# Re-staggered recurrent step: the GRU tail of each slot-attention step moved into the following step's body on VectorE and ScalarE

A Trainium2 kernel in raw Bass, reviewed for correctness before it was run.

## The reference

~~~python
import numpy as np
import jax
import jax.numpy as jnp
def _softmax(x, axis=-1):
    return jax.nn.softmax(x, axis=axis)
def _gelu(x):
    return jax.nn.gelu(x, approximate=True)
def _silu(x):
    return jax.nn.silu(x)
def _sigmoid(x):
    return jax.nn.sigmoid(x)
def _layernorm(x, axis=-1, eps=1e-05):
    m = jnp.mean(x, axis=axis, keepdims=True)
    v = jnp.var(x, axis=axis, keepdims=True)
    return (x - m) / jnp.sqrt(v + eps)
def _scatter_add(tgt, idx, src, axis=0):
    return tgt.at[idx].add(src)
def _segment_sum(src, seg, n):
    return jax.ops.segment_sum(src, seg, n)
kernel_name = 'mk_xattn_ffn_d1_seqx_r8_72af74'
def setup_inputs(seed: int=0):
    np.random.seed(seed)
    _w = jnp.asarray
    def _rec_inputs():
        import jax
        import jax.numpy as jnp
        _rk = jax.random.key(seed)
        x = -9.806e-05 + 1 * jax.random.normal(jax.random.fold_in(_rk, 1), (4, 512, 128), jnp.float32)
        _lenS = 512 - jax.random.randint(jax.random.fold_in(_rk, 7), (4,), 0, max(1, 512 // 4) + 1, jnp.int32)
        _lenS2 = 77 - jax.random.randint(jax.random.fold_in(_rk, 8), (4,), 0, max(1, 77 // 4) + 1, jnp.int32)
        _ctx_1024P = jax.random.normal(jax.random.fold_in(_rk, 11), (4, 16, 128), jnp.float32)
        _ctx_1024c = jax.random.dirichlet(jax.random.fold_in(_rk, 511), 0.3 * jnp.ones((16,), jnp.float32), (4, 77))
        _ctx_1024t = jnp.einsum('bsk,bkd->bsd', _ctx_1024c, _ctx_1024P)
        _ctx_1024t = _ctx_1024t * jax.lax.rsqrt(jnp.mean(jnp.square(_ctx_1024t)) + 1e-12) * 0.953939
        ctx_1024 = -1.52775e-05 + 0.999936 * (_ctx_1024t + 0.3 * jax.random.normal(jax.random.fold_in(_rk, 611), (4, 77, 128), jnp.float32))
        return (x, ctx_1024)
    x, ctx_1024 = _rec_inputs()
    def _L0_xattn_setup():
        import jax, jax.numpy as jnp
        import numpy as np
        D = 128
        NUM_ITERS = 3
        EPS = 1e-06
        SCALE = D ** (-0.5)
        def rmsnorm(x, w, eps=EPS):
            return x * jax.lax.rsqrt(jnp.mean(x * x, axis=-1, keepdims=True) + eps) * w
        def gru_cell(x, h, wih, whh, bih, bhh):
            gx = x @ wih.T + bih
            gh = h @ whh.T + bhh
            xr, xz, xn = jnp.split(gx, 3, axis=-1)
            hr, hz, hn = jnp.split(gh, 3, axis=-1)
            r = jax.nn.sigmoid(xr + hr)
            z = jax.nn.sigmoid(xz + hz)
            n = jnp.tanh(xn + r * hn)
            return (1.0 - z) * n + z * h
        key = jax.random.key(seed)
        ks = jax.random.split(key, 8)
        B, K, M, d = (8, 64, 512, D)
        w_std = d ** (-0.5)
        return {'slots': jax.random.normal(ks[0], (B, K, d), jnp.float32), 'P': jax.random.normal(ks[1], (B, M, d), jnp.float32), 'Wq': jax.random.normal(ks[2], (d, d), jnp.float32) * w_std, 'Wk': jax.random.normal(ks[3], (d, d), jnp.float32) * w_std, 'Wv': jax.random.normal(ks[4], (d, d), jnp.float32) * w_std, 'gru_wih': jax.random.normal(ks[5], (3 * d, d), jnp.float32) * w_std, 'gru_whh': jax.random.normal(ks[6], (3 * d, d), jnp.float32) * w_std, 'gru_bih': jnp.zeros((3 * d,), jnp.float32), 'gru_bhh': jnp.zeros((3 * d,), jnp.float32), 'slot_norm_w': jnp.ones((d,), jnp.float32), 'input_norm_w': jnp.ones((d,), jnp.float32)}
    _L0_xattn_all = _L0_xattn_setup()
    _L0_xattn_in = {k: v for k, v in _L0_xattn_all.items() if k in ('Wq', 'Wk', 'Wv', 'gru_wih', 'gru_whh', 'gru_bih', 'gru_bhh', 'slot_norm_w', 'input_norm_w')}
    del _L0_xattn_all
    def _L0_ffn_setup():
        import jax, jax.numpy as jnp
        import numpy as np
        TOP_K = 2
        def _gelu(x):
            return jax.nn.gelu(x, approximate=False)
        key = jax.random.key(seed)
        ks = jax.random.split(key, 6)
        B, S, D, F, E = (2, 256, 128, 256, 8)
        sc_g = 1.0 / np.sqrt(D)
        def xav(k, shape, fan_in, fan_out):
            lim = np.sqrt(6.0 / (fan_in + fan_out))
            return jax.random.uniform(k, shape, jnp.float32, -lim, lim)
        return {'x': jax.random.normal(ks[0], (B, S, D), jnp.float32), 'Wg': xav(ks[1], (D, E), D, E), 'Wu': xav(ks[2], (E, D, F), D, F), 'Wd': xav(ks[3], (E, F, D), F, D), 'W1': xav(ks[4], (D, F), D, F), 'W2': xav(ks[5], (F, D), F, D)}
    _L0_ffn_all = _L0_ffn_setup()
    _L0_ffn_in = {k: v for k, v in _L0_ffn_all.items() if k in ('Wg', 'Wu', 'Wd', 'W1', 'W2')}
    del _L0_ffn_all
    return {'x': x, 'ctx_1024': ctx_1024, 'L0_xattn_Wq': _L0_xattn_in['Wq'], 'L0_xattn_Wk': _L0_xattn_in['Wk'], 'L0_xattn_Wv': _L0_xattn_in['Wv'], 'L0_xattn_gru_wih': _L0_xattn_in['gru_wih'], 'L0_xattn_gru_whh': _L0_xattn_in['gru_whh'], 'L0_xattn_gru_bih': _L0_xattn_in['gru_bih'], 'L0_xattn_gru_bhh': _L0_xattn_in['gru_bhh'], 'L0_xattn_slot_norm_w': _L0_xattn_in['slot_norm_w'], 'L0_xattn_input_norm_w': _L0_xattn_in['input_norm_w'], 'L0_ffn_Wg': _L0_ffn_in['Wg'], 'L0_ffn_Wu': _L0_ffn_in['Wu'], 'L0_ffn_Wd': _L0_ffn_in['Wd'], 'L0_ffn_W1': _L0_ffn_in['W1'], 'L0_ffn_W2': _L0_ffn_in['W2']}
def reference(x, ctx_1024, L0_xattn_Wq, L0_xattn_Wk, L0_xattn_Wv, L0_xattn_gru_wih, L0_xattn_gru_whh, L0_xattn_gru_bih, L0_xattn_gru_bhh, L0_xattn_slot_norm_w, L0_xattn_input_norm_w, L0_ffn_Wg, L0_ffn_Wu, L0_ffn_Wd, L0_ffn_W1, L0_ffn_W2):
    import jax
    import jax.numpy as jnp
    def _L0_xattn_ref(slots, P, Wq, Wk, Wv, gru_wih, gru_whh, gru_bih, gru_bhh, slot_norm_w, input_norm_w):
        import jax, jax.numpy as jnp
        import numpy as np
        D = 128
        NUM_ITERS = 3
        EPS = 1e-06
        SCALE = D ** (-0.5)
        def rmsnorm(x, w, eps=EPS):
            return x * jax.lax.rsqrt(jnp.mean(x * x, axis=-1, keepdims=True) + eps) * w
        def gru_cell(x, h, wih, whh, bih, bhh):
            gx = x @ wih.T + bih
            gh = h @ whh.T + bhh
            xr, xz, xn = jnp.split(gx, 3, axis=-1)
            hr, hz, hn = jnp.split(gh, 3, axis=-1)
            r = jax.nn.sigmoid(xr + hr)
            z = jax.nn.sigmoid(xz + hz)
            n = jnp.tanh(xn + r * hn)
            return (1.0 - z) * n + z * h
        Pn = rmsnorm(P, input_norm_w)
        k_proj = Pn @ Wk.T
        v_proj = Pn @ Wv.T
        for _ in range(NUM_ITERS):
            sn = rmsnorm(slots, slot_norm_w)
            q_proj = sn @ Wq.T
            scores = jnp.einsum('bkd,bmd->bkm', q_proj, k_proj) * SCALE
            attn = jax.nn.softmax(scores, axis=-2)
            attn = attn / (jnp.sum(attn, axis=-1, keepdims=True) + EPS)
            updates = jnp.einsum('bkm,bmd->bkd', attn, v_proj)
            slots = gru_cell(updates, slots, gru_wih, gru_whh, gru_bih, gru_bhh)
        return slots
    def _L0_ffn_ref(x, Wg, Wu, Wd, W1, W2):
        import jax, jax.numpy as jnp
        import numpy as np
        TOP_K = 2
        def _gelu(x):
            return jax.nn.gelu(x, approximate=False)
        B, S, D = x.shape
        E = Wu.shape[0]
        T = B * S
        xt = x.reshape(T, D)
        probs = jax.nn.softmax(xt @ Wg, axis=-1)
        topv, topi = jax.lax.top_k(probs, TOP_K)
        topv = topv / jnp.sum(topv, axis=-1, keepdims=True)
        cw = jnp.zeros((T, E), x.dtype).at[jnp.arange(T)[:, None], topi].set(topv)
        h = _gelu(jnp.einsum('td,edf->tef', xt, Wu))
        y = jnp.einsum('tef,efd->ted', h, Wd)
        moe = jnp.einsum('ted,te->td', y, cw)
        shared = _gelu(xt @ W1) @ W2
        return (shared + moe).reshape(B, S, D)
    x = x + _L0_xattn_ref(_layernorm(x, axis=-1), ctx_1024, L0_xattn_Wq, L0_xattn_Wk, L0_xattn_Wv, L0_xattn_gru_wih, L0_xattn_gru_whh, L0_xattn_gru_bih, L0_xattn_gru_bhh, L0_xattn_slot_norm_w, L0_xattn_input_norm_w)
    x = x + _L0_ffn_ref(_layernorm(x, axis=-1), L0_ffn_Wg, L0_ffn_Wu, L0_ffn_Wd, L0_ffn_W1, L0_ffn_W2)
    return x
_drawn_inputs = setup_inputs
def setup_inputs(seed=0):
    import zlib
    import numpy as np
    out = dict(_drawn_inputs(seed))
    spreads = {'L0_xattn_gru_bih': (0.0, 0.1),
     'L0_xattn_gru_bhh': (0.0, 0.1),
     'L0_xattn_slot_norm_w': (1.0, 0.2),
     'L0_xattn_input_norm_w': (1.0, 0.2)}
    factors = {}
    for name, (base, spread) in spreads.items():
        noise = np.random.default_rng([zlib.crc32(name.encode()), seed]).standard_normal(out[name].shape)
        drawn = base * np.exp(spread * noise) if base else spread * noise
        out[name] = jnp.asarray(drawn.astype(out[name].dtype))
    for name, factor in factors.items():
        out[name] = (out[name] * factor).astype(out[name].dtype)
    return out
~~~

## The kernel before

This version passed the check below.

Parts that the change does not touch are left out, as marked.

~~~python
import concourse.bass as bass
from concourse import mybir
from contextlib import ExitStack
def slot_attention_moe_kernel(nc: bass.Bass, x, ctx_in, Wq, Wk, Wv, Wih, Whh, bih, bhh,
                              slot_w, input_w, Wg, Wu, Wd, W1, W2, out):
    fp32 = mybir.dt.float32
    f32r = mybir.dt.float32r
    ALU = mybir.AluOpType
    ACT = mybir.ActivationFunctionType
    AX = mybir.AxisListType
    B, S, D = x.shape
    M = ctx_in.shape[1]
    E, _, F = Wu.shape
    P = 128
    NT = S // P
    ROUNDS = 3
    STEPS = ROUNDS * B
    LAST = STEPS - B
    SCALE = float(D) ** -0.5
    RMS_EPS, SUM_EPS, LN_EPS = 1e-6, 1e-6, 1e-5
    FH = F // P
    NF = (E + 1) * FH
    NX = E * FH
    GATES = 3 * D
    NQ = 2 * NT
    WCOLS = 2 * NF * P
    WPART = WCOLS // LAST
    LAG = 4
    UPR, GR, HLR = 3, 3, 6
    VLOW = [0, 1, 4, 8, 12, 16]
    GLOW = [f for f in range(NF) if f not in VLOW]
    ctx = ExitStack()
    with ctx:
        def sb(name, shape, dt=fp32):
            return ctx.enter_context(nc.sbuf_tensor(name, shape, dt))
        def sem(name):
            return ctx.enter_context(nc.semaphore(name))
# ... lines 38 to 130 left out
        bank = [ctx.enter_context(nc.psum_tensor(f"bank{i}", [P, S], fp32)) for i in range(8)]
        SMALL, SCORE, RMSB, SUMB, RB, ZB, HNB, XNB = bank
        T, MID, Y = bank[1], bank[2], bank[7]
        UP = [bank[0], bank[3], bank[4]]
        CB = [bank[5], bank[6]]
# ... lines 136 to 172 left out
        def _(sp):
# ... lines 174 to 179 left out
            for b in range(1, B):
                sp.dma_start(x_tok[:, b * NT:(b + 1) * NT, :], x_v[:, b * NT:(b + 1) * NT, :]).then_inc(in_x[b], 16)
            sp.dma_start(w_down[:, 0:FH, :], W2.rearrange("(h f) d -> f h d", f=P)).then_inc(in_ffn, 16)
            sp.dma_start(w_down[:, FH:NF, :], Wd.rearrange("e (h f) d -> f (e h) d", f=P)).then_inc(in_ffn, 16)
            sp.dma_start(wg_sb[:], Wg).then_inc(in_wg, 16)
            for c in range(B):
                sp.wait_ge(y_added, c + 1)
                sp.dma_start(out_v[c], y_out[:, c * NT:(c + 1) * NT, :]).then_inc(out_stored, 16)
            sp.wait_ge(out_stored, 16 * B)
        @block.gpsimd
        def _(pool):
            nc.gpsimd.memset(ident[:], 0.0).then_inc(ident_zeroed, 1)
            pool.wait_ge(ident_zeroed, 1)
            nc.gpsimd.affine_select(out=ident[:], in_=ident[:], compare_op=ALU.not_equal, fill=1.0, base=0,
                                    pattern=[[-1, P]], channel_multiplier=1).then_inc(ident_ready, 1)
            nc.gpsimd.memset(earlier[:], 1.0).then_inc(mask_set, 1)
            pool.wait_ge(mask_set, 1)
            nc.gpsimd.affine_select(out=earlier[:], in_=earlier[:], compare_op=ALU.is_gt, fill=0.0, base=0,
                                    pattern=[[1, E], [-1, E]], channel_multiplier=0).then_inc(mask_ready, 1)
            for padded in (vals_hi[:], vals_lo[:], g_hi[:, 0:2, :], g_lo[:, 0:2, :]):
                nc.gpsimd.memset(padded.bitcast(fp32), 0.0).then_inc(pads_zeroed, 1)
            pool.wait_ge(powers_ready, 1)
            def ln_pow(n, slot):
                pool.wait_ge(ln_var, n + 1)
                nc.gpsimd.tensor_tensor(ln_r[:, slot, :], var_e[:, slot, :], powers[:], ALU.pow).then_inc(ln_rstd, 1)
            def low_half(s, b):
                pool.wait_ge(hi_ready, s + 1)
                nc.gpsimd.tensor_tensor(in_lo[:, b * S:(b + 1) * S], h_t[:, b, :],
                                        in_hi[:, b * S:(b + 1) * S].bitcast(fp32), ALU.subtract).then_inc(lo_ready, 1)
            def vals_low(b):
                pool.wait_ge(pads_zeroed, 4)
                pool.wait_ge(vals_hi_ready, b + 1)
                nc.gpsimd.tensor_tensor(vals_lo[0:M, b, :], vals[:, b % 2, :], vals_hi[0:M, b, :].bitcast(fp32),
                                        ALU.subtract).then_inc(vals_ready, 1)
            def body(k, b, lo):
                on = lambda first, last: lo is None or first <= lo <= last
                if on(1, STEPS):
                    pool.wait_ge(n_act, k)
                    nc.gpsimd.tensor_tensor(diff[:], h_t[:, (b - 1) % B, :], nn[:, (b - 1) % 2, :],
                                            ALU.subtract).then_inc(diff_ready, 1)
                if on(-2, STEPS - 3):
                    pool.wait_ge(rms_arg, k + 3)
                    nc.gpsimd.tensor_tensor(fac[:, 0:NT], stat[:, 0:NT], powers[:], ALU.pow).then_inc(rms_ready, 1)
                if on(1, LAST):
                    part = bass.ds((k - 1) * WPART, WPART)
                    nc.gpsimd.tensor_tensor(w_lo[:, part], w_ffn[:, part], w_hi[:, part].bitcast(fp32),
                                            ALU.subtract).then_inc(w_lo_ready, 1)
                if on(-3, STEPS - 4):
                    low_half(k + 3, (b + 3) % B)
            ln_pow(0, 0)
            ln_pow(1, 1)
            pool.wait_ge(ctx_mean, 1)
            nc.gpsimd.tensor_tensor(ctx_rms[:], ctx_ms[:], powers[0:M, 0:B], ALU.pow).then_inc(ctx_rstd, 1)
            low_half(0, 0)
            body(-2, (-2) % B, -2)
            ln_pow(2, 0)
            vals_low(0)
            vals_low(1)
# ... lines 238 to 241 left out
            body(0, 0, 0)
            with pool.Fori(1, LAST - B + 2, B) as i:
                for j in range(B):
                    body(i + j, (1 + j) % B, None)
            for k in range(LAST + 1, STEPS):
                body(k, k % B, k)
            ln_pow(B, 0)
            body(STEPS, STEPS % B, STEPS)
            def chunk(c, static):
                for f in GLOW:
                    if f == 5 and static != B - 1:
                        ln_pow(B + c + 1, 0)
                    pool.wait_ge(g_hi_ready, NF * c + f + 1)
                    nc.gpsimd.tensor_tensor(g_lo[:, f % HLR, :], gc[:, f % GR, :], g_hi[:, f % HLR, :].bitcast(fp32),
                                            ALU.subtract).then_inc(g_lo_ready, 1)
            chunk(0, 0)
            with pool.Fori(1, B - 1) as c:
# ... lines 259 to 261 left out
        def _(act):
# ... lines 263 to 266 left out
            act.dma_start(gru_nat[:, 3:6, :], Whh.rearrange("(a p) d -> p a d", p=P)).then_inc(in_gru, 16)
            act.dma_start(w_up[:, 0:FH, :], W1.rearrange("d (h f) -> d h f", f=P)).then_inc(in_ffn, 16)
            act.dma_start(w_ffn[:, FH * P:NF * P].rearrange("d (e f) -> d e f", e=E),
                          Wu.rearrange("e d f -> d e f")).then_inc(in_ffn, 16)
            act.wait_ge(ones_ready, 1)
            nc.scalar.activation(warm[:], ones[:], ACT.Exp)
# ... lines 273 to 275 left out
            act.wait_ge(cols_copied, 1)
            nc.scalar.activation(key_w[:], bank[1][:, 0:D], ACT.Copy, scale=cols[:, 7:8]).then_inc(keyw_ready, 1)
            act.wait_ge(gru_turned, 1)
            nc.scalar.activation(wih_t[:], bank[4][:, 0:GATES], ACT.Copy).then_inc(wih_ready, 1)
            def first_slots(b):
                act.wait_ge(ln_turned, b + 1)
                nc.scalar.activation(h_t[:, b, :], bank[6 + b % 2][:], ACT.Copy).then_inc(ln_copied, 1)
            def square(s, b, lo):
                if lo is None or lo >= B:
                    act.wait_ge(h_ready, s - B + 1)
                else:
                    act.wait_ge(ln_copied, s + 1)
                nc.scalar.activation(sq[:, b % 2, :], h_t[:, b, :], ACT.Square).then_inc(sq_ready, 1)
            def high_half(b):
                nc.scalar.activation(in_hi[:, b * S:(b + 1) * S], h_t[:, b, :], ACT.Copy).then_inc(hi_ready, 1)
            def vals_high(b):
# ... lines 292 to 294 left out
                nc.scalar.activation(vals[:, b % 2, :], bank[4 + b % 2][0:M, 0:GATES], ACT.Copy,
                                     scale=ctx_rms[:, b:b + 1]).then_inc(vals_copied, 1)
                nc.scalar.activation(vals_hi[0:M, b, :], bank[4 + b % 2][0:M, 0:GATES], ACT.Copy,
                                     scale=ctx_rms[:, b:b + 1]).then_inc(vals_hi_ready, 1)
            def body(k, b, lo):
                on = lambda first, last: lo is None or first <= lo <= last
                if on(0, STEPS - 1):
                    act.wait_ge(attn_ready, k + 1)
                    nc.scalar.activation(attn_hi[0:M, b % 2, :], attn[:], ACT.Copy).then_inc(attn_hi_ready, 1)
                if on(-1, STEPS - 2):
                    p = (b + 1) % 2
                    act.wait_ge(nmax_ready, k + 2)
                    nc.scalar.activation(expo[:, p, :], score[:, p, :], ACT.Exp, bias=nmax[:, p:p + 1],
                                         scale=ctx_rms[:, (b + 1) % B:(b + 1) % B + 1],
                                         accum_out=esum[:, p:p + 1]).then_inc(exp_ready, 1)
                if on(0, STEPS - 1):
                    act.wait_ge(hn_done, k + 1)
                    nc.scalar.activation(hn[:], HNB[:], ACT.Identity, scale=0.5, bias=half_b[:, 2:3]).then_inc(hn_act, 1)
                    act.wait_ge(r_done, k + 1)
                    nc.scalar.activation(tr[:], RB[:], ACT.Tanh, scale=0.5, bias=half_b[:, 0:1]).then_inc(r_act, 1)
                if on(-3, STEPS - 4):
                    square(k + 3, (b + 3) % B, None if lo is None else lo + 3)
                if on(0, STEPS - 1):
                    act.wait_ge(z_done, k + 1)
                    nc.scalar.activation(tz[:, b % 2, :], ZB[:], ACT.Tanh, scale=0.5, bias=half_b[:, 1:2]).then_inc(z_act, 1)
                if on(-3, STEPS - 4):
                    high_half((b + 3) % B)
                if on(-2, STEPS - 3):
                    act.wait_ge(rms_spread, k + 3)
                    nc.scalar.activation(rms_b[:], RMSB[0:M, :], ACT.Copy).then_inc(rms_copied, 1)
                if on(0, STEPS - 1):
                    act.wait_ge(pre_ready, k + 1)
                    nc.scalar.activation(nn[:, b % 2, :], pre[:], ACT.Tanh, bias=cols[:, 2:3]).then_inc(n_act, 1)
            first_slots(0)
            square(0, 0, 0)
            high_half(0)
            first_slots(1)
            act.wait_ge(gru_turned, 2)
            nc.scalar.activation(whh_hi[:], bank[5][:, 0:GATES], ACT.Copy).then_inc(whh_hi_ready, 1)
            act.wait_ge(in_ctx, 16)
            for b in range(B):
                if b:
                    act.wait_ge(ctx_squared, b)
                nc.scalar.activation(ctx_sq[:], ctx_tok[:, b, :], ACT.Square,
                                     accum_out=ctx_ss[:, b:b + 1]).then_inc(ctx_squared, 1)
            act.wait_ge(valw_done, 1)
            nc.scalar.activation(val_w[:], bank[3][:, 0:GATES], ACT.Copy, scale=cols[:, 7:8]).then_inc(valw_ready, 1)
            body(-2, (-2) % B, -2)
            act.wait_ge(ctx_rstd, 1)
            act.wait_ge(pads_zeroed, 4)
            vals_high(0)
            vals_high(1)
            first_slots(2)
            body(-1, (-1) % B, -1)
            vals_high(2)
            vals_high(3)
            first_slots(3)
            act.wait_ge(bias_ready, 1)
            body(0, 0, 0)
            with act.Fori(1, LAST - B + 2, B) as i:
                for j in range(B):
                    body(i + j, (1 + j) % B, None)
            for k in range(LAST + 1, STEPS):
                body(k, k % B, k)
            def expert_input(b):
                act.wait_ge(ln_turned, B + b + 1)
                nc.scalar.activation(xn_t, MID[:], ACT.Copy).then_inc(ln_copied, 1)
                nc.scalar.activation(in_hi[:, bass.ds(b * S, S)], MID[:], ACT.Copy).then_inc(xn_hi_ready, 1)
            def gap(b):
                act.wait_ge(gap_arg, b + 1)
                nc.scalar.activation(tgap[:], arg[:], ACT.Tanh).then_inc(gap_ready, 1)
            def hidden_high(c, f, wrapped):
                if f >= FH:
                    act.wait_ge(scaled, NX * c + f - FH + 1)
                if f >= HLR or wrapped:
                    act.wait_ge(down_done, NF * c + f - HLR + 1)
                src = gc if f >= FH else g
                nc.scalar.activation(g_hi[:, f % HLR, :], src[:, f % GR, :], ACT.Copy).then_inc(g_hi_ready, 1)
            def copy_y(c):
# ... lines 374 to 401 left out
        def _(dve):
            nc.vector.memset(ones[:], 1.0).then_inc(ones_ready, 1)
            nc.vector.memset(powers[:], -0.5).then_inc(powers_ready, 1)
            nc.vector.memset(fac[:, NT:NQ], 1.0).then_inc(fac_set, 1)
            dve.wait_ge(ident_ready, 1)
            nc.vector.tensor_tensor(sel_sum[:], ident[0:2 * NQ, 0:NQ], ident[0:2 * NQ, NQ:2 * NQ],
                                    ALU.add).then_inc(selsum_ready, 1)
            dve.wait_ge(selsum_ready, 1)
            nc.vector.tensor_copy(sel[:], sel_sum[:].unsqueeze(2).broadcast_to([2 * NQ, NQ, P])).then_inc(sel_ready, 1)
# ... lines 411 to 418 left out
            def ln_args(n, slot):
                dve.wait_ge(ln_mv, NT * (n + 1))
                nc.vector.tensor_scalar(var_e[:, slot, :], mv[:, slot, :, 1], LN_EPS, None, ALU.add).then_inc(ln_var, 1)
            def ln_stat(n, slot, b):
                ln_spread(slot, b)
# ... lines 424 to 426 left out
            def normalise(n, slot, b, turned):
# ... lines 428 to 430 left out
                for j in range(NT):
                    last = nc.vector.tensor_scalar(xn_tok[:, slot, j, :], rows_at(b, j), mv[:, slot, j, 0:1],
                                                   ln_r[:, slot, j:j + 1], ALU.subtract, ALU.mult)
                last.then_inc(ln_scaled, 1)
            dve.wait_ge(in_x[0], 16)
            ln_stat(0, 0, 0)
            dve.wait_ge(cols_done, 1)
            nc.vector.tensor_copy(cols[:], bank[2][:, 0:8]).then_inc(cols_copied, 1)
            normalise(0, 0, 0, None)
            dve.wait_ge(in_x[1], 16)
            ln_stat(1, 1, 1)
            dve.wait_ge(keys_done, 1)
            nc.vector.tensor_scalar(keys[:], bank[0][:, 0:B * M], cols[:, 6:7], SCALE,
                                    ALU.mult, ALU.mult).then_inc(keys_copied, 1)
            dve.wait_ge(keys_copied, 1)
            nc.vector.tensor_copy(keys_hi[:], keys[:]).then_inc(keys_hi_ready, 1)
            dve.wait_ge(keys_hi_ready, 1)
            nc.vector.tensor_tensor(keys_lo[:], keys[:], keys_hi[:].bitcast(fp32), ALU.subtract).then_inc(keys_ready, 1)
            normalise(1, 1, 1, None)
            dve.wait_ge(ctx_squared, B)
            nc.vector.tensor_scalar(ctx_ms[:], ctx_ss[:], 1.0 / D, RMS_EPS, ALU.mult, ALU.add).then_inc(ctx_mean, 1)
            dve.wait_ge(whh_hi_ready, 1)
            nc.vector.tensor_tensor(whh_lo[:], bank[5][:, 0:GATES], whh_hi[:].bitcast(fp32),
                                    ALU.subtract).then_inc(whh_ready, 1)
            def body(k, b, lo):
                on = lambda first, last: lo is None or first <= lo <= last
                if on(0, STEPS - 1):
                    p = b % 2
                    dve.wait_ge(sum_spread, k + 1)
                    nc.vector.scalar_tensor_tensor(attn[:], expo[:, p, :], rsum[:, p:p + 1], SUMB[0:M, :],
                                                   ALU.mult, ALU.mult).then_inc(attn_ready, 1)
                if on(-1, STEPS - 2):
                    dve.wait_ge(scores_done, k + 2)
                    dve.wait_ge(rms_copied, k + 2)
                if on(1, LAST):
                    if lo is None or lo == 1:
                        dve.wait_ge(in_ffn, 64)
                        dve.wait_ge(rms_copied, k + 2)
                    part = bass.ds((k - 1) * WPART, WPART)
                    nc.vector.tensor_scalar(w_hi[:, part], w_ffn[:, part], 1.0, None, ALU.mult).then_inc(w_hi_ready, 1)
                if on(-1, STEPS - 2):
                    p = (b + 1) % 2
                    bn_ = (b + 1) % B
                    nc.vector.tensor_tensor_reduce(out=score[:, p, :], in0=SCORE[0:M, :], in1=rms_b[:], scale=1.0,
                                                   scalar=-3.0e38, op0=ALU.mult, op1=ALU.max,
                                                   accum_out=smax[:, p:p + 1]).then_inc(score_ready, 1)
                    dve.wait_ge(score_ready, k + 2)
                    nc.vector.tensor_scalar(nmax[:, p:p + 1], smax[:, p:p + 1], ctx_rms[:, bn_:bn_ + 1], -1.0,
                                            ALU.mult, ALU.mult).then_inc(nmax_ready, 1)
                if on(-2, STEPS - 3):
                    dve.wait_ge(sq_summed, k + 3)
                    nc.vector.tensor_scalar(stat[:, 0:NT], SMALL[:, 0:NT], 1.0 / D, RMS_EPS,
                                            ALU.mult, ALU.add).then_inc(rms_arg, 1)
                if on(0, STEPS - 1):
                    dve.wait_ge(attn_hi_ready, k + 1)
                    nc.vector.tensor_tensor(attn_lo[0:M, b % 2, :], attn[:], attn_hi[0:M, b % 2, :].bitcast(fp32),
                                            ALU.subtract).then_inc(attn_split, 1)
                if on(-1, STEPS - 2):
                    p = (b + 1) % 2
                    dve.wait_ge(exp_ready, k + 2)
                    nc.vector.reciprocal(rsum[:, p:p + 1], esum[:, p:p + 1]).then_inc(rsum_ready, 1)
                if on(1, STEPS):
                    p = (b - 1) % 2
                    dve.wait_ge(diff_ready, k)
                    nc.vector.scalar_tensor_tensor(zd[:], tz[:, p, :], 1.0, diff[:],
                                                   ALU.add, ALU.mult).then_inc(zd_ready, 1)
                if on(-1, STEPS - 2):
                    dve.wait_ge(attn_summed, k + 2)
                    nc.vector.tensor_scalar(stat[:, NT:NQ], SMALL[:, NT:NQ], SUM_EPS, None, ALU.add).then_inc(sum_arg, 1)
                    dve.wait_ge(sum_arg, k + 2)
                    nc.vector.reciprocal(fac[:, NT:NQ], stat[:, NT:NQ]).then_inc(sum_ready, 1)
                if on(-2, STEPS - 2):
                    if on(-2, STEPS - 3):
                        dve.wait_ge(rms_ready, k + 3)
                    if on(-1, STEPS - 2):
                        dve.wait_ge(sum_ready, k + 2)
                    else:
                        dve.wait_ge(fac_set, 1)
                    nc.vector.tensor_copy(fac_hl[:, 0:NQ], fac[:]).then_inc(fac_hi, 1)
                    dve.wait_ge(fac_hi, k + 3)
                    nc.vector.tensor_tensor(fac_hl[:, NQ:2 * NQ], fac[:], fac_hl[:, 0:NQ].bitcast(fp32),
                                            ALU.subtract).then_inc(fac_split, 1)
                if on(-2, STEPS - 2):
                    dve.wait_ge(fac_turned, k + 3)
                    nc.vector.tensor_copy(fac_row[:], SMALL[0:2 * NQ, P:2 * P]).then_inc(row_ready, 1)
                if on(1, STEPS):
                    p = (b - 1) % 2
                    dve.wait_ge(zd_ready, k)
                    nc.vector.scalar_tensor_tensor(h_t[:, (b - 1) % B, :], zd[:], 0.5, nn[:, p, :],
                                                   ALU.mult, ALU.add).then_inc(h_ready, 1)
                if on(0, STEPS - 1):
                    dve.wait_ge(r_act, k + 1)
                    dve.wait_ge(hn_act, k + 1)
                    nc.vector.scalar_tensor_tensor(rn[:], tr[:], 1.0, hn[:], ALU.add, ALU.mult).then_inc(rn_ready, 1)
                if on(0, STEPS - 1):
                    dve.wait_ge(xn_done, k + 1)
                    dve.wait_ge(rn_ready, k + 1)
                    nc.vector.tensor_tensor(pre[:], rn[:], XNB[:], ALU.add).then_inc(pre_ready, 1)
            body(-2, (-2) % B, -2)
            dve.wait_ge(in_x[2], 16)
            ln_stat(2, 0, 2)
            normalise(2, 0, 2, 1)
            dve.wait_ge(ctx_rstd, 1)
            body(-1, (-1) % B, -1)
            dve.wait_ge(in_x[3], 16)
            ln_stat(3, 1, 3)
            normalise(3, 1, 3, 2)
            nc.vector.tensor_tensor(half_b[:, 0:2], cols[:, 0:2], cols[:, 3:5], ALU.add).then_inc(bias_sum, 1)
            nc.vector.tensor_copy(half_b[:, 2:3], cols[:, 5:6]).then_inc(bias_sum, 1)
            dve.wait_ge(bias_sum, 2)
            nc.vector.tensor_scalar(half_b[:], half_b[:], 0.5, None, ALU.mult).then_inc(bias_ready, 1)
            body(0, 0, 0)
            with dve.Fori(1, LAST - B + 2, B) as i:
                for j in range(B):
                    body(i + j, (1 + j) % B, None)
            def residual(b):
                dve.wait_ge(h_turned, b + 1)
                nc.vector.tensor_tensor(x_tok[:, b * NT:(b + 1) * NT, :], x_tok[:, b * NT:(b + 1) * NT, :],
                                        T[:].rearrange("p (j d) -> p j d", d=D), ALU.add).then_inc(x1_ready, 1)
            def input_low(b):
                dve.wait_ge(xn_hi_ready, b + 1)
                own = bass.ds(b * S, S)
                nc.vector.tensor_tensor(in_lo[:, own], xn_t, in_hi[:, own].bitcast(fp32),
                                        ALU.subtract).then_inc(xn_lo_ready, 1)
            ROUTE = 9
            def rank_experts(b, part):
                own = lg[:].unsqueeze(3).broadcast_to([P, NT, E, E])
                other = lg[:].unsqueeze(2).broadcast_to([P, NT, E, E])
# ... lines 559 to 568 left out
                nc.vector.tensor_tensor(flat(tie), flat(eq), earlier[:].rearrange("p e f -> p (e f)").unsqueeze(1)
                                        .broadcast_to([P, NT, E * E]), ALU.mult).then_inc(route, 1)
                dve.wait_ge(route, ROUTE * b + 4)
                nc.vector.tensor_tensor(flat(ahead), flat(tie), flat(gt), ALU.add).then_inc(route, 1)
            def sum_of_two(b):
                dve.wait_ge(route, ROUTE * b + 5)
                nc.vector.reduce_sum(rank[:], ahead[:], AX.X).then_inc(route, 1)
                dve.wait_ge(route, ROUTE * b + 6)
                nc.vector.scalar_tensor_tensor(top[:], rank[:], 1.5, lg[:], ALU.is_lt, ALU.mult).then_inc(route, 1)
                nc.vector.tensor_scalar(half_top[:], rank[:], 1.5, 0.5, ALU.is_lt, ALU.mult).then_inc(route, 1)
                dve.wait_ge(route, ROUTE * b + 7)
                nc.vector.reduce_sum(pair[:], top[:], AX.X).then_inc(route, 1)
                dve.wait_ge(route, ROUTE * b + 9)
                nc.vector.scalar_tensor_tensor(arg[:], pair[:].unsqueeze(2).broadcast_to([P, NT, E]), -0.5, lg[:],
                                               ALU.mult, ALU.add).then_inc(gap_arg, 1)
            def weigh_experts(b, first):
                dve.wait_ge(gap_ready, b + 1)
                nc.vector.scalar_tensor_tensor(cw[:], tgap[:], 1.0, half_top[:], ALU.add, ALU.mult).then_inc(cw_chain, 1)
                dve.wait_ge(cw_chain, 2 * b + 1)
                if not first:
# ... lines 589 to 591 left out
                nc.vector.tensor_tensor(cw_hl[:, :, 1, :], cw[:], cw_hl[:, :, 0, :].bitcast(fp32),
                                        ALU.subtract).then_inc(cw_split, 1)
            def weight_rows(b):
                dve.wait_ge(cw_turned, b + 1)
                nc.vector.tensor_scalar(cw_row[:, bass.ds(b * S, S)], MID[0:2 * E, :], 1.0, None,
                                        ALU.mult).then_inc(cwrow_ready, 1)
            for k in range(LAST + 1, STEPS - 1):
                body(k, k % B, k)
# ... lines 600 to 610 left out
            def store(c):
                dve.wait_ge(y_turned, c + 1)
                own = bass.ds(c * NT, NT)
                nc.vector.tensor_tensor(y_out[:, own, :], x_tok[:, own, :], T[:].rearrange("p (j d) -> p j d", d=D),
                                        ALU.add).then_inc(y_added, 1)
            def low_half(c, f):
                dve.wait_ge(g_hi_ready, NF * c + f + 1)
                src = gc if f >= FH else g
                nc.vector.tensor_tensor(g_lo[:, f % HLR, :], src[:, f % GR, :], g_hi[:, f % HLR, :].bitcast(fp32),
                                        ALU.subtract).then_inc(v_lo_ready, 1)
            def between(c, f, static):
                if static != 0 and f == 8:
# ... lines 623 to 630 left out
                if f == 0 or f == 1:
                    if f == 0:
                        dve.wait_ge(x1_ready, 2 if static == 0 else B)
                    for j in (2 * f, 2 * f + 1):
                        nc.vector.bn_stats(bn[:, 0, j, :], rows_at(c + 1, j)).then_inc(ln_stats, 1)
# ... lines 636 to 651 left out
            def chunk(c, static):
                for f in range(NF):
# ... lines 654 to 656 left out
                    if f >= FH:
# ... lines 658 to 674 left out
                        nc.vector.tensor_tensor(gc[:, f % GR, :], g[:, f % GR, :], CB[e % 2][:],
                                                ALU.mult).then_inc(scaled, 1)
                    if f - 1 in VLOW:
                        low_half(c, f - 1)
# ... lines 679 to 685 left out
        def _(pe):
            def split_mm(dst, w_h, w_l, a_h, a_l, start=True, stop=True):
                nc.tensor.matmul(dst, w_h, a_l, start=start, stop=False)
                nc.tensor.matmul(dst, w_l, a_h, start=False, stop=False)
# ... lines 690 to 695 left out
            pe.wait_ge(in_wkq, 32)
            nc.tensor.matmul(bank[1][:, 0:D], wk_nat[:], wq_nat[:], start=True, stop=True).then_inc(keyw_done, 1)
            pe.wait_ge(in_rows, 64)
            nc.tensor.transpose(bank[2][:, 0:8], rows[:], ident[0:8, 0:8]).then_inc(cols_done, 1)
# ... lines 700 to 705 left out
            pe.wait_ge(keyw_ready, 1)
            nc.tensor.matmul(bank[0][:, 0:B * M], key_w[:], ctx_t[:], start=True, stop=True).then_inc(keys_done, 1)
            def turn_norm(n, slot, dst):
                pe.wait_ge(ln_scaled, n + 1)
# ... lines 710 to 712 left out
            def project_values(b):
                if b >= 2:
                    pe.wait_ge(vals_hi_ready, b - 1)
                nc.tensor.matmul(bank[4 + b % 2][0:M, 0:GATES], ctx_t[:, b * M:(b + 1) * M], val_w[:],
                                 start=True, stop=True).then_inc(vals_done, 1)
            turn_norm(0, 0, bank[6])
            pe.wait_ge(in_wv, 16)
            pe.wait_ge(wih_ready, 1)
            nc.tensor.matmul(bank[3][:, 0:GATES], wv_nat[:], wih_t[:], start=True, stop=True).then_inc(valw_done, 1)
            turn_norm(1, 1, bank[7])
            def body(k, b, lo):
                on = lambda first, last: lo is None or first <= lo <= last
                def hidden(dst, n, b, stop):
                    own = slice(b * S, (b + 1) * S)
                    cols_of = slice(n * D, (n + 1) * D)
                    return split_mm(dst[:], whh_hi[:, cols_of], whh_lo[:, cols_of], in_hi[:, own], in_lo[:, own],
                                    stop=stop)
                def context(dst, n, start):
                    cols_of = slice(n * D, (n + 1) * D)
                    return split_mm(dst[:], vals_hi[:, b, cols_of], vals_lo[:, b, cols_of], attn_hi[:, b % 2, :],
# ... lines 733 to 737 left out
                if on(-2, STEPS - 3):
                    pe.wait_ge(sq_ready, k + 3)
                    for j in range(NT):
                        last = nc.tensor.matmul(SMALL[:, j:j + 1], sq[:, b % 2, j * P:(j + 1) * P], ones[:],
                                                start=True, stop=True)
                    last.then_inc(sq_summed, 1)
                if on(0, STEPS - 1):
                    if on(1, STEPS - 1):
                        pe.wait_ge(hn_act, k)
                    hidden(HNB, 2, b, True).then_inc(hn_done, 1)
                    hidden(RB, 0, b, False)
                if on(-1, STEPS - 2):
                    p = (b + 1) % 2
                    pe.wait_ge(rsum_ready, k + 2)
                    for j in range(NT):
                        last = nc.tensor.matmul(SMALL[:, NT + j:NT + j + 1], expo[:, p, j * P:(j + 1) * P],
                                                rsum[:, p:p + 1], start=True, stop=True)
                    last.then_inc(attn_summed, 1)
                if on(0, STEPS - 1):
                    pe.wait_ge(attn_split, k + 1)
                    context(RB, 0, False).then_inc(r_done, 1)
                if on(-2, STEPS - 2):
                    pe.wait_ge(fac_split, k + 3)
                    nc.tensor.transpose(SMALL[0:2 * NQ, P:2 * P], fac_hl[:].bitcast(fp32), ident[:]).then_inc(fac_turned, 1)
                if on(0, STEPS - 1):
                    context(ZB, 1, False).then_inc(z_done, 1)
                    if on(1, STEPS - 1):
                        pe.wait_ge(pre_ready, k)
                    context(XNB, 2, True).then_inc(xn_done, 1)
                if on(-2, STEPS - 2):
                    pe.wait_ge(row_ready, k + 3)
                if on(-1, STEPS - 2):
                    for j in range(NT):
                        last = nc.tensor.matmul(SUMB[:, j * P:(j + 1) * P], sel[:, NT + j, :], fac_row[:],
                                                start=True, stop=True)
                    last.then_inc(sum_spread, 1)
                if on(-2, STEPS - 3):
                    for j in range(NT):
                        last = nc.tensor.matmul(RMSB[:, j * P:(j + 1) * P], sel[:, j, :], fac_row[:],
                                                start=True, stop=True)
                    last.then_inc(rms_spread, 1)
                    n = (b + 2) % B
                    pe.wait_ge(lo_ready, k + 3)
                    split_mm(SCORE[0:M, :], keys_hi[:, n * M:(n + 1) * M], keys_lo[:, n * M:(n + 1) * M],
                             in_hi[:, n * S:(n + 1) * S], in_lo[:, n * S:(n + 1) * S]).then_inc(scores_done, 1)
            pe.wait_ge(ones_ready, 1)
            pe.wait_ge(sel_ready, 1)
            pe.wait_ge(keys_ready, 1)
            body(-2, (-2) % B, -2)
            pe.wait_ge(valw_ready, 1)
            pe.wait_ge(whh_ready, 1)
            project_values(0)
            project_values(1)
            pe.wait_ge(ln_copied, 1)
            turn_norm(2, 0, bank[6])
            body(-1, (-1) % B, -1)
            project_values(2)
# ... lines 795 to 799 left out
            body(0, 0, 0)
            with pe.Fori(1, LAST - B + 2, B) as i:
                for j in range(B):
                    body(i + j, (1 + j) % B, None)
            def turn_h(b):
                pe.wait_ge(h_ready, STEPS - B + b + 1)
# ... lines 806 to 822 left out
            def up(c, f, first):
# ... lines 824 to 836 left out
                if f >= UPR or not first:
                    pe.wait_ge(gelu_done, NF * c + f - UPR + 1)
                split_mm(UP[f % UPR][:], w_hi[:, n], w_lo[:, n], in_hi[:, own], in_lo[:, own]).then_inc(up_done, 1)
                if f >= FH and f % FH == 1 and not (first and f == FH + 1):
                    spread_weights(c, f // FH - 1)
            def spread_weights(c, e):
                nc.tensor.matmul(CB[e % 2][:], sel[:, e, :], cw_row[:, bass.ds(c * S, S)],
                                 start=True, stop=True).then_inc(cw_spread, 1)
            def down(c, f, static):
                if f in VLOW:
# ... lines 847 to 891 left out
            logits(0)
            pe.wait_ge(w_lo_ready, LAST)
            for f in range(LAG):
                up(0, f, True)
# ... lines 896 to 903 left out
_INS = ['x', 'ctx_1024', 'L0_xattn_Wq', 'L0_xattn_Wk', 'L0_xattn_Wv', 'L0_xattn_gru_wih', 'L0_xattn_gru_whh',
        'L0_xattn_gru_bih', 'L0_xattn_gru_bhh', 'L0_xattn_slot_norm_w', 'L0_xattn_input_norm_w',
        'L0_ffn_Wg', 'L0_ffn_Wu', 'L0_ffn_Wd', 'L0_ffn_W1', 'L0_ffn_W2']
_OUTS = [((4, 512, 128), 'float32')]
def kernel(**inputs):
# ... lines 909 to 914 left out
    for name in _INS:
        a = _np.ascontiguousarray(inputs[name])
        arrays[f"in_{name}_dram"] = a
        args.append(nc.dram_tensor(f"in_{name}_dram", a.shape, _mybir.dt.from_np(a.dtype), kind="ExternalInput").ap())
    for i, (shape, dtype) in enumerate(_OUTS):
        dt = _mybir.dt.from_np(_np.dtype(dtype))
        args.append(nc.dram_tensor(f"out_{i}_dram", shape, dt, kind="ExternalOutput").ap())
# ... lines 922 to 925 left out
~~~

## The change

The change shortens the critical chain of each attention/GRU step. The candidate gate's `rn`, `pre` and `nn` for step k-1 are now computed inside body k on VectorE and ScalarE. On TensorE the `XNB` product follows the factor broadcasts, and on GpSimd the rms power comes first. The squares and high halves move to the end of ScalarE's body, and the FFN weight split on VectorE moves into the wait for the attention sums. ScalarE runs one extra body to finish the last candidate, and a new `rn_ready` wait protects `hn` and `tr`.

~~~diff
--- before.py
+++ after.py
@@ -212,15 +212,15 @@
                 nc.gpsimd.tensor_tensor(vals_lo[0:M, b, :], vals[:, b % 2, :], vals_hi[0:M, b, :].bitcast(fp32),
                                         ALU.subtract).then_inc(vals_ready, 1)
             def body(k, b, lo):
                 on = lambda first, last: lo is None or first <= lo <= last
+                if on(-2, STEPS - 3):
+                    pool.wait_ge(rms_arg, k + 3)
+                    nc.gpsimd.tensor_tensor(fac[:, 0:NT], stat[:, 0:NT], powers[:], ALU.pow).then_inc(rms_ready, 1)
                 if on(1, STEPS):
                     pool.wait_ge(n_act, k)
                     nc.gpsimd.tensor_tensor(diff[:], h_t[:, (b - 1) % B, :], nn[:, (b - 1) % 2, :],
                                             ALU.subtract).then_inc(diff_ready, 1)
-                if on(-2, STEPS - 3):
-                    pool.wait_ge(rms_arg, k + 3)
-                    nc.gpsimd.tensor_tensor(fac[:, 0:NT], stat[:, 0:NT], powers[:], ALU.pow).then_inc(rms_ready, 1)
                 if on(1, LAST):
                     part = bass.ds((k - 1) * WPART, WPART)
                     nc.gpsimd.tensor_tensor(w_lo[:, part], w_ffn[:, part], w_hi[:, part].bitcast(fp32),
                                             ALU.subtract).then_inc(w_lo_ready, 1)
@@ -306,26 +306,26 @@
                     act.wait_ge(nmax_ready, k + 2)
                     nc.scalar.activation(expo[:, p, :], score[:, p, :], ACT.Exp, bias=nmax[:, p:p + 1],
                                          scale=ctx_rms[:, (b + 1) % B:(b + 1) % B + 1],
                                          accum_out=esum[:, p:p + 1]).then_inc(exp_ready, 1)
+                if on(1, STEPS):
+                    act.wait_ge(pre_ready, k)
+                    nc.scalar.activation(nn[:, (b - 1) % 2, :], pre[:], ACT.Tanh, bias=cols[:, 2:3]).then_inc(n_act, 1)
                 if on(0, STEPS - 1):
+                    if on(1, STEPS - 1):
+                        act.wait_ge(rn_ready, k)
                     act.wait_ge(hn_done, k + 1)
                     nc.scalar.activation(hn[:], HNB[:], ACT.Identity, scale=0.5, bias=half_b[:, 2:3]).then_inc(hn_act, 1)
                     act.wait_ge(r_done, k + 1)
                     nc.scalar.activation(tr[:], RB[:], ACT.Tanh, scale=0.5, bias=half_b[:, 0:1]).then_inc(r_act, 1)
-                if on(-3, STEPS - 4):
-                    square(k + 3, (b + 3) % B, None if lo is None else lo + 3)
-                if on(0, STEPS - 1):
                     act.wait_ge(z_done, k + 1)
                     nc.scalar.activation(tz[:, b % 2, :], ZB[:], ACT.Tanh, scale=0.5, bias=half_b[:, 1:2]).then_inc(z_act, 1)
-                if on(-3, STEPS - 4):
-                    high_half((b + 3) % B)
                 if on(-2, STEPS - 3):
                     act.wait_ge(rms_spread, k + 3)
                     nc.scalar.activation(rms_b[:], RMSB[0:M, :], ACT.Copy).then_inc(rms_copied, 1)
-                if on(0, STEPS - 1):
-                    act.wait_ge(pre_ready, k + 1)
-                    nc.scalar.activation(nn[:, b % 2, :], pre[:], ACT.Tanh, bias=cols[:, 2:3]).then_inc(n_act, 1)
+                if on(-3, STEPS - 4):
+                    square(k + 3, (b + 3) % B, None if lo is None else lo + 3)
+                    high_half((b + 3) % B)
             first_slots(0)
             square(0, 0, 0)
             high_half(0)
             first_slots(1)
@@ -353,9 +353,9 @@
             body(0, 0, 0)
             with act.Fori(1, LAST - B + 2, B) as i:
                 for j in range(B):
                     body(i + j, (1 + j) % B, None)
-            for k in range(LAST + 1, STEPS):
+            for k in range(LAST + 1, STEPS + 1):
                 body(k, k % B, k)
             def expert_input(b):
                 act.wait_ge(ln_turned, B + b + 1)
                 nc.scalar.activation(xn_t, MID[:], ACT.Copy).then_inc(ln_copied, 1)
@@ -458,17 +458,19 @@
                     p = b % 2
                     dve.wait_ge(sum_spread, k + 1)
                     nc.vector.scalar_tensor_tensor(attn[:], expo[:, p, :], rsum[:, p:p + 1], SUMB[0:M, :],
                                                    ALU.mult, ALU.mult).then_inc(attn_ready, 1)
+                if on(1, STEPS):
+                    dve.wait_ge(r_act, k)
+                    dve.wait_ge(hn_act, k)
+                    nc.vector.scalar_tensor_tensor(rn[:], tr[:], 1.0, hn[:], ALU.add, ALU.mult).then_inc(rn_ready, 1)
                 if on(-1, STEPS - 2):
                     dve.wait_ge(scores_done, k + 2)
                     dve.wait_ge(rms_copied, k + 2)
-                if on(1, LAST):
-                    if lo is None or lo == 1:
-                        dve.wait_ge(in_ffn, 64)
-                        dve.wait_ge(rms_copied, k + 2)
-                    part = bass.ds((k - 1) * WPART, WPART)
-                    nc.vector.tensor_scalar(w_hi[:, part], w_ffn[:, part], 1.0, None, ALU.mult).then_inc(w_hi_ready, 1)
+                if on(1, STEPS):
+                    dve.wait_ge(xn_done, k)
+                    dve.wait_ge(rn_ready, k)
+                    nc.vector.tensor_tensor(pre[:], rn[:], XNB[:], ALU.add).then_inc(pre_ready, 1)
                 if on(-1, STEPS - 2):
                     p = (b + 1) % 2
                     bn_ = (b + 1) % B
                     nc.vector.tensor_tensor_reduce(out=score[:, p, :], in0=SCORE[0:M, :], in1=rms_b[:], scale=1.0,
@@ -476,25 +478,25 @@
                                                    accum_out=smax[:, p:p + 1]).then_inc(score_ready, 1)
                     dve.wait_ge(score_ready, k + 2)
                     nc.vector.tensor_scalar(nmax[:, p:p + 1], smax[:, p:p + 1], ctx_rms[:, bn_:bn_ + 1], -1.0,
                                             ALU.mult, ALU.mult).then_inc(nmax_ready, 1)
+                if on(0, STEPS - 1):
+                    dve.wait_ge(attn_hi_ready, k + 1)
+                    nc.vector.tensor_tensor(attn_lo[0:M, b % 2, :], attn[:], attn_hi[0:M, b % 2, :].bitcast(fp32),
+                                            ALU.subtract).then_inc(attn_split, 1)
                 if on(-2, STEPS - 3):
                     dve.wait_ge(sq_summed, k + 3)
                     nc.vector.tensor_scalar(stat[:, 0:NT], SMALL[:, 0:NT], 1.0 / D, RMS_EPS,
                                             ALU.mult, ALU.add).then_inc(rms_arg, 1)
-                if on(0, STEPS - 1):
-                    dve.wait_ge(attn_hi_ready, k + 1)
-                    nc.vector.tensor_tensor(attn_lo[0:M, b % 2, :], attn[:], attn_hi[0:M, b % 2, :].bitcast(fp32),
-                                            ALU.subtract).then_inc(attn_split, 1)
                 if on(-1, STEPS - 2):
                     p = (b + 1) % 2
                     dve.wait_ge(exp_ready, k + 2)
                     nc.vector.reciprocal(rsum[:, p:p + 1], esum[:, p:p + 1]).then_inc(rsum_ready, 1)
-                if on(1, STEPS):
-                    p = (b - 1) % 2
-                    dve.wait_ge(diff_ready, k)
-                    nc.vector.scalar_tensor_tensor(zd[:], tz[:, p, :], 1.0, diff[:],
-                                                   ALU.add, ALU.mult).then_inc(zd_ready, 1)
+                if on(1, LAST):
+                    if lo is None or lo == 1:
+                        dve.wait_ge(in_ffn, 64)
+                    part = bass.ds((k - 1) * WPART, WPART)
+                    nc.vector.tensor_scalar(w_hi[:, part], w_ffn[:, part], 1.0, None, ALU.mult).then_inc(w_hi_ready, 1)
                 if on(-1, STEPS - 2):
                     dve.wait_ge(attn_summed, k + 2)
                     nc.vector.tensor_scalar(stat[:, NT:NQ], SMALL[:, NT:NQ], SUM_EPS, None, ALU.add).then_inc(sum_arg, 1)
                     dve.wait_ge(sum_arg, k + 2)
@@ -514,19 +516,16 @@
                     dve.wait_ge(fac_turned, k + 3)
                     nc.vector.tensor_copy(fac_row[:], SMALL[0:2 * NQ, P:2 * P]).then_inc(row_ready, 1)
                 if on(1, STEPS):
                     p = (b - 1) % 2
+                    dve.wait_ge(diff_ready, k)
+                    nc.vector.scalar_tensor_tensor(zd[:], tz[:, p, :], 1.0, diff[:],
+                                                   ALU.add, ALU.mult).then_inc(zd_ready, 1)
+                if on(1, STEPS):
+                    p = (b - 1) % 2
                     dve.wait_ge(zd_ready, k)
                     nc.vector.scalar_tensor_tensor(h_t[:, (b - 1) % B, :], zd[:], 0.5, nn[:, p, :],
                                                    ALU.mult, ALU.add).then_inc(h_ready, 1)
-                if on(0, STEPS - 1):
-                    dve.wait_ge(r_act, k + 1)
-                    dve.wait_ge(hn_act, k + 1)
-                    nc.vector.scalar_tensor_tensor(rn[:], tr[:], 1.0, hn[:], ALU.add, ALU.mult).then_inc(rn_ready, 1)
-                if on(0, STEPS - 1):
-                    dve.wait_ge(xn_done, k + 1)
-                    dve.wait_ge(rn_ready, k + 1)
-                    nc.vector.tensor_tensor(pre[:], rn[:], XNB[:], ALU.add).then_inc(pre_ready, 1)
             body(-2, (-2) % B, -2)
             dve.wait_ge(in_x[2], 16)
             ln_stat(2, 0, 2)
             normalise(2, 0, 2, 1)
@@ -760,11 +759,8 @@
                     pe.wait_ge(fac_split, k + 3)
                     nc.tensor.transpose(SMALL[0:2 * NQ, P:2 * P], fac_hl[:].bitcast(fp32), ident[:]).then_inc(fac_turned, 1)
                 if on(0, STEPS - 1):
                     context(ZB, 1, False).then_inc(z_done, 1)
-                    if on(1, STEPS - 1):
-                        pe.wait_ge(pre_ready, k)
-                    context(XNB, 2, True).then_inc(xn_done, 1)
                 if on(-2, STEPS - 2):
                     pe.wait_ge(row_ready, k + 3)
                 if on(-1, STEPS - 2):
                     for j in range(NT):
@@ -775,8 +771,13 @@
                     for j in range(NT):
                         last = nc.tensor.matmul(RMSB[:, j * P:(j + 1) * P], sel[:, j, :], fac_row[:],
                                                 start=True, stop=True)
                     last.then_inc(rms_spread, 1)
+                if on(0, STEPS - 1):
+                    if on(1, STEPS - 1):
+                        pe.wait_ge(pre_ready, k)
+                    context(XNB, 2, True).then_inc(xn_done, 1)
+                if on(-2, STEPS - 3):
                     n = (b + 2) % B
                     pe.wait_ge(lo_ready, k + 3)
                     split_mm(SCORE[0:M, :], keys_hi[:, n * M:(n + 1) * M], keys_lo[:, n * M:(n + 1) * M],
                              in_hi[:, n * S:(n + 1) * S], in_lo[:, n * S:(n + 1) * S]).then_inc(scores_done, 1)
~~~

## The check

The check is the build for the chip, then a run in the instruction-level simulator with its race detector on. The run must end, and the outputs must be finite and agree with the reference within bounds. The ways it can end:

A. it passes
B. a data race: two accesses to the same memory (SBUF, PSUM or DRAM) that nothing orders, a PSUM bank conflict among them
C. a semaphore race: a wait that different increments can meet, or an increment or clear that is not ordered with a wait and can change what the wait sees
D. deadlock or hang: instructions wait on each other for ever, whether the build finds the cycle, the simulator stops, or the run times out
E. NaN or inf turns up in an output or on the way
F. wrong values: finite, but they differ from the reference by more than the check allows
G. a read of memory that was never written or still holds another tile's data, or an access out of bounds
H. the build refuses the kernel: no space, an operand or instruction that the hardware rules do not allow, or a check of the builder such as low-precision accumulation
I. the chip stops the program with an error

## The review, before the run

Constants: B=4, STEPS=12, LAST=8, NT=4, WPART = 2·18·128/8 = 576.

**Least trusted place: the FFN weight split, `w_hi` (VectorE) to `w_lo` (GpSimd).** GpSimd's body computes `w_lo[:, part] = w_ffn[:, part] - w_hi[:, part]` for k=1..8 with no wait of its own. Nothing shown in that body waits on `w_hi_ready`. The order was inherited from `pool.wait_ge(rms_arg, k + 3)`. In the old VectorE body `w_hi` came before the `stat[:, 0:NT]` instruction that increments `rms_arg`, so `rms_arg` at k+3 implied that the part was written.

The new VectorE order in body k is: attn, rn, pre, score, nmax, attn_lo, stat (`rms_arg`), `rsum`, **w_hi**, then the sum factors. So `rms_arg` = k+3 is now reached before `w_hi` is issued.

GpSimd's only other wait before `w_lo` in body k is `n_act >= k`. That comes from ScalarE's `nn`, which waits on `pre_ready >= k`. `pre` precedes `w_hi` in the same VectorE body, so this gives no order either. The preceding `low_half(k + 2)` depends on `hi_ready`, then `h_ready` k-1, which is body k-1.

Example k=2: GpSimd needs `rms_arg >= 5` and `n_act >= 2`. Both can hold while VectorE is still waiting for `exp_ready >= 4` ahead of `rsum`, or is in the middle of `w_hi[:, 576:1152]`. GpSimd may then read those columns.

At k=1 it is worse. `dve.wait_ge(in_ffn, 64)` now also follows `rms_arg`, so GpSimd's read of `w_ffn` has lost its order against the weight DMAs as well. Typical timing may hide this, because `nn` and `diff` take a while. There is still no happens-before edge, and a race detector should report it.

**Checked and found ordered:**
- `hn`, `tr`: ScalarE overwrites them only after `act.wait_ge(rn_ready, k)`. VectorE's `rn` in body k waits `r_act` and `hn_act` at k from the previous body.
- `pre`: rewritten in body k+1 after `zd` waited `diff_ready` k, which implies `n_act` k.
- `nn` parity: body k+2 overwrites body k's slot after `pre_ready` k+2, which follows `h` of body k in VectorE order.
- `tz`: `zd` sees body k-1's value through `diff_ready`, `n_act` and ScalarE order. The overwrite in body k+1 follows `attn_ready` k+2, after `zd`.
- `diff`: the next write needs `n_act` k+1, hence `pre` k+1, after `zd` k.
- `XNB`: `pe.wait_ge(pre_ready, k)` still guards the overwrite, and `xn_done` k comes from the previous body.
- `SMALL`, `SUMB`, `RMSB`, `SCORE`: `rsum_ready`, `fac_split` and `row_ready` still separate TensorE's writes from the readers.
- `in_hi`/`in_lo`: written after `z_done` k+1, so after the hidden products that read the old contents.
- `sq`: `sq_ready` k+3 still comes from ScalarE's body k-1. At k=-2, waiting for `rms_spread` before `square(1)` makes no cycle, since TensorE's body -2 needs only `square(0)`.

**Counts.** `pre_ready`, `rn_ready` and `n_act` each reach 12. ScalarE's loop now includes k=12, and VectorE's and GpSimd's existing k=12 bodies match it. The `XNB` wait, then `pre`, then the next `XNB` makes no cycle.

**Tail.** ScalarE now waits for `pre_ready` 12 before `expert_input`. A hidden VectorE wait on expert work ahead of its body 12 would deadlock; the omitted lines prevent closing this, but the race arises at k=1, long before.

**Numerics, shapes, build.** The operations and access patterns are unchanged, so there is no new operand rule to break. If the early read landed, `w_lo` could take unwritten bytes, but the missing order is the first fault.

A 4%, B 85%, C 1%, D 4%, E 1%, F 2%, G 3%, H 0%, I 0%

Forecast: B

## The result

The version failed with a data race.

~~~text
RaceCondition: Single-core race (core 0)
READ(w_ffn) without proper synchronization with prior op WRITE(w_ffn) that updates in_ffn to 16, but this READ only waited on in_ffn >= 0. The prior op is SDMA packets on HWDGE queue of Activation (qActDynamicHW) engines 0,1,2,3,4,5,6,7,8,9,10,11,12,13,14,15 (#5 on engine 0).
Prior Instruction I-345 : ACT DMACopy out=[dt.float32@w_ffn_set:[[4608, 128], [1, 256]]] in=[dt.float32@in_L0_ffn_W1_dram_set:[[256, 128], [1, 256]]] queue=qActDynamicHW mode=Copy oob_is_err=True cce_op=AluOpType.bypass single_packet=False ant_dge_precooked=True  update:S[in_ffn]+=16
Current Instruction I-135 :  PL TensorTensor out=[dt.float32r@w_lo_set:R[Pool_tmp_146][[4608, 128], [1, 576]]] in=[dt.float32@w_ffn_set:R[Pool_tmp_142][[4608, 128], [1, 576]], dt.float32@w_hi_set:R[Pool_tmp_144][[4608, 128], [1, 576]]] op=AluOpType.subtract  update:S[w_lo_ready]++1
~~~

## The repair

A later version passed the same check. Against the failing version:

~~~diff
--- before.py
+++ after.py
@@ -211,18 +211,20 @@
                 pool.wait_ge(vals_hi_ready, b + 1)
                 nc.gpsimd.tensor_tensor(vals_lo[0:M, b, :], vals[:, b % 2, :], vals_hi[0:M, b, :].bitcast(fp32),
                                         ALU.subtract).then_inc(vals_ready, 1)
             def body(k, b, lo):
                 on = lambda first, last: lo is None or first <= lo <= last
                 if on(-2, STEPS - 3):
                     pool.wait_ge(rms_arg, k + 3)
                     nc.gpsimd.tensor_tensor(fac[:, 0:NT], stat[:, 0:NT], powers[:], ALU.pow).then_inc(rms_ready, 1)
                 if on(1, STEPS):
+                    if on(1, LAST):
+                        pool.wait_ge(w_hi_ready, k)
                     pool.wait_ge(n_act, k)
                     nc.gpsimd.tensor_tensor(diff[:], h_t[:, (b - 1) % B, :], nn[:, (b - 1) % 2, :],
                                             ALU.subtract).then_inc(diff_ready, 1)
                 if on(1, LAST):
                     part = bass.ds((k - 1) * WPART, WPART)
                     nc.gpsimd.tensor_tensor(w_lo[:, part], w_ffn[:, part], w_hi[:, part].bitcast(fp32),
                                             ALU.subtract).then_inc(w_lo_ready, 1)
                 if on(-3, STEPS - 4):
                     low_half(k + 3, (b + 3) % B)
~~~

## Why

**The fault.** GpSimd's body computes `w_lo[:, part] = w_ffn[:, part] - w_hi[:, part]` for k = 1 to 8, and neither version before the repair gives that instruction a wait of its own. Its order was carried by another wait in the same body, `pool.wait_ge(rms_arg, k + 3)`.

In the passing version, VectorE's body k ran in this order:
- `dve.wait_ge(in_ffn, 64)`
- the `tensor_scalar` into `w_hi[:, part]`
- later, the `stat[:, 0:NT]` instruction, which increments `rms_arg` to k+3

So `rms_arg` at k+3 implied that the four weight DMAs (4 × 16 = 64) had landed and that this part of `w_hi` was written.

The change moved the `w_hi` block, with its `in_ffn` wait, below the `rsum` reciprocal. `stat` now increments `rms_arg` before VectorE reaches either. GpSimd's other wait before `w_lo`, `pool.wait_ge(n_act, k)`, leads back through ScalarE's `nn` to `pre_ready` k. VectorE increments that in body k, also ahead of the `w_hi` block. No other wait in that body comes before `w_lo`.

**The message.** The prior write is the W1 DMA. Its pattern is 256 columns with no offset printed. The code places W1 in the first `FH * P` = 256 columns and Wu from `FH*P` on. The reader covers 576 columns from (k-1)·576: columns 0 to 575 at k = 1, and 576 onwards from k = 2. Only k = 1 overlaps the W1 write, and that is the first body of GpSimd's loop. "only waited on in_ffn >= 0" says that no `in_ffn` wait reached GpSimd by any path. On VectorE the first `in_ffn` wait comes in that same body k = 1, after `rms_arg` = 4 and `pre_ready` = 1, the values GpSimd depends on there.

**A second open pair.** VectorE's write of `w_hi[:, part]` and GpSimd's read of it were unordered for the same reason, for every k from 1 to 8. The tool stopped at the `w_ffn` pair, so a separate report on `w_hi` was not run.

**The repair.** Only `if on(1, LAST):` and `pool.wait_ge(w_hi_ready, k)` were added. VectorE increments `w_hi_ready` once per body for k = 1 to 8, so the count is k exactly when part k is written. The guard stops at 8, where the increments stop.

The wait orders `w_lo` after `w_hi` directly. It also orders `w_lo` after the DMAs through VectorE's `in_ffn` wait, which stands before `w_hi`. This is a cure: it adds the missing producer-to-consumer edge for both operands.

The wait stands before `diff`, so it delays `diff` too. VectorE needs `diff_ready` only for `zd`, which follows `w_hi` in its body, and the passing run shows no cycle. Placing the wait between `diff` and `w_lo` should order the same accesses (not run).

**Not involved.** The repaired version keeps all of these:
- the moved `rn`, `pre`, `nn`, `zd` and `XNB` work
- ScalarE's extra body, and the `rn_ready` wait in ScalarE's bodies 1 to 11
- the swap of the rms power and `diff` on GpSimd
- the deleted second `dve.wait_ge(rms_copied, k + 2)`, which repeated one still present earlier in the body

**Not settled.** The output does not show whether the early read took wrong bytes in the simulated run, nor how wide the timing margin was.

## On a chip

Yes, it could do harm: the Trainium skill's "Trainium Architecture — The Big Picture" says the engines run in parallel, ordered only by semaphores, and calls unsynchronised access to the same memory a real hazard. GpSimd could subtract before VectorE finished `w_hi`, or before the DMA filled `w_ffn`, which would leave a wrong low half of the FFN weights. The page names a hardware error for such access on PSUM only, and these buffers, which a DMA and GpSimd access, are not there. How often the timing would expose it is not shown.

## The review in hindsight

The review forecast B and named the right place. The deciding step was writing out VectorE's new order and comparing it with what GpSimd waits for: "`rms_arg` = k+3 is now reached before `w_hi` is issued." It then closed the other route by following `n_act` to `pre_ready` and finding `pre` ahead of `w_hi` as well.

It also named the pair the tool reported, in the sentence on k=1 about the lost order against the weight DMAs. Its main worked example was `w_hi` at k=2, which is a valid unordered pair but not the one the detector named. The column arithmetic, 576 per part against W1's 256, would have shown that the W1 write meets only the first part. One detail of that example does not hold: ScalarE issues `expo`, which increments `exp_ready`, ahead of `nn`, so `n_act` >= 2 implies `exp_ready` >= 4, and VectorE could no longer be held by that wait. It could still be in `rsum` or in the middle of `w_hi`, as the example also says, so the conclusion stands.

## What to carry to other kernels

When instructions are reordered within one engine, list what each semaphore increment implied for its waiters through program order, not only the value that it announces. A consumer with no wait on its own producer may depend on an unrelated semaphore incremented later on the producer's engine, and moving the producer below that increment removes the order. A DMA wait that moves along with the producer also takes away the order against that DMA from an engine that inherited it through an increment which the wait now follows. Give such a consumer a wait on its producer's own semaphore, counted per trip.
